# A change to a kernel

A Trainium2 kernel in raw Bass. Each change is traced through the code before it is run; then its result is given, and at the end why.

## The inputs

From the reference program:

~~~python
kernel_name = 'mk_decoder_preln_d4_seqx_r8_a0a6e4'
~~~

The reference program's inputs, by name, type and shape:

~~~text
x: float32 [16, 128, 128]
ctx_1024: float32 [16, 128, 128]
fside_SxS2_0: float32 [128, 128]
L0_attn_W_attn: float32 [128, 384]
L0_attn_W_proj: float32 [128, 128]
L0_xattn_ifgate_w: float32 [16, 384]
L0_xattn_ifgate_b: float32 [16]
L0_xattn_outnorm_w: float32 [128]
L0_ffn_w_gate: float32 [128, 8]
L0_ffn_w_noise: float32 [128, 8]
L0_ffn_Wd: float32 [8, 128, 64]
L0_ffn_bd: float32 [8, 64]
L0_ffn_Wu: float32 [8, 64, 128]
L0_ffn_bu: float32 [8, 128]
L1_attn_rotation_params: float32 [16, 8]
L1_attn_entangle_params: float32 [16, 8]
L1_xattn_ln_g: float32 [128]
L1_xattn_ln_b: float32 [128]
L1_xattn_cln_g: float32 [128]
L1_xattn_cln_b: float32 [128]
L1_xattn_Wq: float32 [128, 1024]
L1_xattn_Wkv: float32 [128, 128]
L1_xattn_Wo: float32 [1024, 128]
L1_xattn_Wff1: float32 [128, 1024]
L1_xattn_Wff2: float32 [512, 128]
L1_ffn_W1: float32 [512, 128]
L1_ffn_b1: float32 [512]
L1_ffn_W2: float32 [128, 512]
L1_ffn_b2: float32 [128]
L1_ffn_scale: float32 []
L2_attn_W_in: float32 [128, 512]
L2_attn_conv_w: float32 [256, 1, 4]
L2_attn_conv_b: float32 [256]
L2_attn_W_x: float32 [256, 96]
L2_attn_W_dt: float32 [64, 256]
L2_attn_b_dt: float32 [256]
L2_attn_A_log: float32 [256, 16]
L2_attn_D_param: float32 [256]
L2_attn_W_out: float32 [256, 128]
L2_xattn_W_q: float32 [128, 1024]
L2_xattn_W_k: float32 [128, 1024]
L2_xattn_W_v: float32 [128, 1024]
L2_xattn_W_out: float32 [1024, 128]
L2_xattn_b_out: float32 [128]
L2_ffn_w_gate: float32 [352, 128]
L2_ffn_w_up: float32 [352, 128]
L2_ffn_w_down: float32 [128, 352]
L3_attn_Wq: float32 [128, 512]
L3_attn_bq: float32 [512]
L3_attn_Wk: float32 [128, 512]
L3_attn_bk: float32 [512]
L3_attn_Wv: float32 [128, 512]
L3_attn_bv: float32 [512]
L3_attn_Wo: float32 [512, 128]
L3_attn_bo: float32 [128]
L3_attn_alpha: float32 [8, 64]
L3_attn_aug_param: float32 [1, 8, 64]
L3_attn_ln_scale: float32 [128]
L3_attn_ln_bias: float32 [128]
L3_xattn_w: float32 [1, 1, 128]
L3_xattn_u: float32 [1, 1, 128]
L3_ffn_gate_w: float32 [14, 128]
L3_ffn_w1: float32 [14, 128, 256]
L3_ffn_b1: float32 [14, 256]
L3_ffn_w2: float32 [14, 256, 128]
L3_ffn_b2: float32 [14, 128]
~~~

## The kernel

This version passes the check below. Parts that the changes do not touch are left out, as marked.

~~~python
from contextlib import ExitStack
import numpy as np
import concourse.bass as bass
from concourse import mybir
from concourse.alu_op_type import AluOpType as ALU
F32 = mybir.dt.float32
BF16 = mybir.dt.bfloat16
U32 = mybir.dt.uint32
I32 = mybir.dt.int32
ACT = mybir.ActivationFunctionType
AX = mybir.AxisListType
P = 128
NB = 16
D = 128
QUAD = 4
NQ = NB // QUAD
TOK = NB * P
QT = QUAD * P
# ... lines 19 to 21 left out
LAYOUT = {
    "const": dict(ident=(128, 128), mask_qk=(128, 128), mask_kq=(128, 128), decay=(128, 128),
                  heads=(128, 16), heads16=(128, 8), sel_e=(24, 512), low=(128, 84), rows3=(128, 32), pair16=(128, 2)),
    "l0_attn": dict(wq=(128, 128), wk=(128, 128), wv=(128, 128), wo=(128, 128)),
    "l0_mlstm": dict(wg=(128, 48), bias=(128, 2), gain=(128, 128)),
    "l0_moe": dict(wg=(128, 8), wd=(128, 512), bd=(128, 4), wu=(128, 512), bu=(24, 128)),
# ... lines 28 to 34 left out
    "l2_ffn": dict(wg=(128, 384), wu=(128, 384), wd=(128, 352)),
# ... lines 36 to 71 left out
        self.nc, self.G, self.tag, self.stack, self.sems = nc, G, tag, ExitStack(), []
# ... lines 73 to 106 left out
def row_stats(nc, s, src, eps, twice=False):
    HALF = NB // 2
# ... lines 109 to 123 left out
        both, apart, spread, apart2 = (small[:, n, bs] for n in range(4))
# ... lines 125 to 151 left out
def variances(nc, dve, own, done, G, bs, eps, twice, link=None):
    st, both, apart, spread = (G.st[:, bs], *(G.spread[:, n, bs] for n in range(3)))
# ... lines 154 to 162 left out
    nc.vector.tensor_scalar(G.rs[:, bs], apart, 1.0 / D, eps, ALU.mult, ALU.add).then_inc(done, 1)
def scales(nc, pool, own, done, G, bs, eps, twice):
    rs, rs2, var, neg_half = G.rs[:, bs], G.rs2[:, bs], G.var[:, bs], G.neg_half[:, bs]
    power = nc.gpsimd.tensor_tensor(rs, rs, neg_half, ALU.pow)
    if not twice:
        power.then_inc(done, 1)
# ... lines 169 to 175 left out
    nc.gpsimd.tensor_tensor(rs, rs, rs2, ALU.mult).then_inc(done, 1)
# ... lines 177 to 182 left out
    def __init__(self, nc, G, s, first=NB - QUAD, twice=False, eps=1e-5):
        self.nc, self.G, self.first, self.twice, self.eps = nc, G, first, twice, eps
# ... lines 185 to 187 left out
        G.begun = self
# ... lines 189 to 210 left out
class Rest:
    def __init__(self, nc, G, s, begun):
        self.nc, self.G, self.first, self.applied, self.twice, self.eps = nc, G, begun.first, begun.applied, begun.twice, begun.eps
# ... lines 214 to 221 left out
    def share(self, b, me):
        return (b % QUAD == QUAD - 1) == bool(me)
    def early(self, eng, ops, me, q=None):
        for b in range(self.applied, self.first):
            if self.share(b, me) and q in (None, b // QUAD):
                normal(ops, self.G, b).then_inc(self.normed[me], 1)
    def late(self, eng, ops, me, q=None):
        eng.wait_ge(self.scaled, 1)
        for b in range(self.first, NB):
            if self.share(b, me) and q in (None, b // QUAD):
                normal(ops, self.G, b).then_inc(self.normed[me], 1)
    def wait_normed(self, pe, q):
        for me in range(2):
            after(pe, self.normed[me], sum(self.share(b, me) for b in range(self.applied, QUAD * (q + 1))))
class Lead:
    def __init__(self, nc, G, s, weights, banks, gT=None, bT=None):
        self.nc, self.G, self.weights, self.banks, self.gT, self.bT = nc, G, weights, banks, gT, bT
        self.spent, G.spent = G.spent, []
        for handle in G.cleared:
            nc.release_semaphore(handle)
        G.cleared = []
        begun, G.begun = G.begun, None
# ... lines 244 to 251 left out
        nc, G = self.nc, self.G
# ... lines 253 to 258 left out
    def scalar(self, act, q):
        nc, G = self.nc, self.G
        act.wait_ge(self.turned, q + 1)
        dst, bank = G.xnT[:, q * QUAD:(q + 1) * QUAD, :], heads4(G.ps[:, self.banks[q], :])
# ... lines 263 to 268 left out
def layernorm(nc, G, tag, weights, src=None, outT=None, eps=1e-5, gT=None, bT=None, also=None, also_act=None,
              also_pool=None, also_pe=None, fetch=None, more=(), twice=False):
    outT = G.xnT if outT is None else outT
    begun = None
    if src is None:
        src, begun, G.begun = (lambda b: G.x[:, b, :]), G.begun, None
    first, G.started = not G.started, True
    spent, G.spent = G.spent, []
    for handle in G.cleared:
        nc.release_semaphore(handle)
    G.cleared = []
# ... lines 280 to 365 left out
def wide_attention(nc, G, cfg, gT=None, bT=None):
    U, DV, HALF = 2, 64, 4
    STEPS = NB * U
# ... lines 369 to 372 left out
    with Scope(nc, G, cfg.tag) as s:
# ... lines 374 to 386 left out
        (b_made, b_set, x_ready, p_made, q_set, k_set, v_set, scored, bias_added, maxed, exped, inverted, normed, turned,
         copied, summed, o_copied, out_made, added) = (s.sem(n) for n in (
             "b_made", "b_set", "x_ready", "p_made", "q_set", "k_set", "v_set", "scored", "bias_added", "maxed", "exped",
# ... lines 390 to 392 left out
        engine = {name: eng for name, _, _, _, eng in cfg.proj}
# ... lines 394 to 399 left out
        def due(D, late):
            found = [(name, D // U + ahead_of) for name, parity, late_, ahead_of, _ in cfg.proj if (parity, late_) == (D % U, late)]
            return [(name, b) for name, b in found if b < NB] if D < STEPS else []
        def finished(D):
            b = (D - 4) // U
            return b if D >= 4 and D % U == 0 and b < NB else None
        order = [(name, 0) for name in first]
        for D in range(STEPS + 3):
# ... lines 408 to 415 left out
        def wait_taken(eng, m):
# ... lines 417 to 421 left out
            elif name == "kv":
# ... lines 423 to 429 left out
        def _(pe):
            def project(name, b):
# ... lines 432 to 438 left out
                elif name[0] == "v":
                    c0 = 512 * int(name[1])
                    mm = nc.tensor.matmul(bank, cfg.kvT[:, b, :], cfg.w["v"][:, c0:c0 + 512], start=True, stop=True)
                else:
                    tokens = G.xnT if name[0] == "q" else cfg.kvT
# ... lines 444 to 448 left out
            def scores(D):
                b, u = D // U, D % U
                pe.wait_ge(q_set, U * b + u + 1)
                pe.wait_ge(k_set, U * b + u + 1 if own else b + 1)
                if cfg.bias:
                    after(pe, bias_added, 2 * D)
                else:
                    after(pe, exped, 2 * (D - 1))
# ... lines 457 to 469 left out
            def times_v(D):
                b, u = D // U, D % U
                pe.wait_ge(copied, 2 * D + 2)
                pe.wait_ge(v_set, U * b + u + 1 if own else b + 1)
# ... lines 474 to 486 left out
            def finish(b):
                pe.wait_ge(o_copied, U * (b + 1))
# ... lines 489 to 501 left out
            for D in range(STEPS + 3):
# ... lines 503 to 508 left out
                if D < STEPS:
                    scores(D)
                if 2 <= D < STEPS + 2:
                    times_v(D - 2)
                if 1 <= D < STEPS + 1:
# ... lines 514 to 518 left out
                if 1 <= D < STEPS + 1:
# ... lines 520 to 524 left out
        def take(eng, me, name, b):
# ... lines 526 to 530 left out
            if name[0] in "qk":
                after(eng, scored, U * (b - 1))
            if name[0] == "v" or name == "kv":
                after(eng, summed, U * (b - VS + 1))
# ... lines 535 to 537 left out
            elif name[0] == "v":
                c0 = 512 * int(name[1])
                copy(v_sb[:, b % VS, c0:c0 + 512], bank).then_inc(v_set, 1)
            elif name[0] == "q":
# ... lines 542 to 547 left out
        def _(act):
            def take_o(D):
                b, u = D // U, D % U
# ... lines 551 to 553 left out
            def exponentials(D, n):
# ... lines 555 to 561 left out
                ins.then_inc(exped, 1)
# ... lines 563 to 570 left out
            for D in range(STEPS + 2):
                if own and 2 <= D:
                    take_o(D - 2)
                if D < STEPS:
# ... lines 575 to 582 left out
                if D < STEPS:
# ... lines 584 to 591 left out
        def _(dve):
            def maximum(D, n):
                if n == 0:
                    dve.wait_ge(scored, D + 1)
                after(dve, exped, 2 * (D - 2) + n + 1)
                values = S_of(D, n)
                if cfg.bias:
                    values = biased[:, D % 2, n, :]
                    nc.vector.tensor_tensor(values, S_of(D, n), cfg.bias(D % U, n), ALU.add).then_inc(bias_added, 1)
# ... lines 601 to 606 left out
            def invert(D, n):
                dve.wait_ge(exped, 2 * D + n + 1)
                after(dve, normed, 2 * (D - 2) + n + 1)
                nc.vector.reciprocal(recip[:, D % 2, n, :], row_sum[:, D % 2, n, :]).then_inc(inverted, 1)
            def add(b):
                dve.wait_ge(out_made, b + 1)
                if cfg.b_out is not None and b % QUAD == 0:
                    dve.wait_ge(x_ready, b // QUAD + 1)
                nc.vector.tensor_tensor(G.x[:, b, :], G.x[:, b, :], ring("out", b)[:, 0:P], ALU.add).then_inc(added, 1)
                if ahead:
                    dve.wait_ge(added, b + 1)
                    ahead.stats(b)
# ... lines 619 to 626 left out
            for D in range(STEPS + 3):
                if D < U and cfg.bias_ready:
                    cfg.bias_ready(dve, D)
                if 1 <= D < STEPS + 1:
                    invert(D - 1, 1)
                if D < STEPS:
# ... lines 633 to 638 left out
                if 1 <= D < STEPS + 1:
# ... lines 640 to 642 left out
                if D < STEPS:
# ... lines 644 to 646 left out
                if 1 <= D < STEPS + 1:
# ... lines 648 to 654 left out
                if cfg.beside and D < STEPS:
# ... lines 656 to 658 left out
        def _(pool):
# ... lines 660 to 664 left out
            for D in range(STEPS):
# ... lines 666 to 671 left out
                if cfg.b_out is not None and D % (U * QUAD) == 1:
                    q = D // (U * QUAD)
                    x = G.x[:, q * QUAD:(q + 1) * QUAD, :]
                    nc.gpsimd.tensor_tensor(x, x, b_rows[:].unsqueeze(1).broadcast_to([P, QUAD, P]), ALU.add).then_inc(x_ready, 1)
                if ahead and D == U * ahead.first + 3:
                    ahead.scales(pool)
                if ahead and D > U * ahead.first + 3 and ahead.applied < ahead.first:
                    ahead.apply(pool, nc.gpsimd, 3)
def narrow_attention(nc, G, tag, w=None, q_scale=None, prepare=None):
    H, DH, U, VP = 16, 8, 2, 32
    SCALE = DH ** -0.5
    STEPS = NB * U
    projected = w is not None
# ... lines 685 to 688 left out
    first, G.started = not G.started, True
    with Scope(nc, G, tag) as s:
# ... lines 691 to 704 left out
        (masked, p_made, p_taken, q_set, v_set, k_ready, scored, maxed, exped, row_summed, row_inverted, evened, turned, copied, summed,
         o_copied, o_turned, inverted, normed, out_made, added, consts, rest_seen) = (s.sem(n) for n in (
             "masked", "p_made", "p_taken", "q_set", "v_set", "k_ready", "scored", "maxed", "exped", "row_summed", "row_inverted",
# ... lines 708 to 712 left out
        DONE = OUT_LAG + U * ahead.first
        Q, K, V, E = (slice(n * P, (n + 1) * P) for n in range(4))
        block = s.block()
        at = lambda t: (t // U, t % U)
# ... lines 717 to 728 left out
        def _(pe):
            def project(b):
# ... lines 731 to 733 left out
                tokens = G.xnT[:, b, :]
# ... lines 735 to 737 left out
            def scores(t):
# ... lines 739 to 742 left out
                after(pe, exped, t - 1)
# ... lines 744 to 752 left out
            def turn(t):
                if projected:
                    pe.wait_ge(evened, t + 1)
                else:
                    pe.wait_ge(exped, t + 1)
# ... lines 758 to 783 left out
            def finish(b):
# ... lines 785 to 790 left out
                else:
                    pe.wait_ge(o_copied, U * (b + 1))
# ... lines 793 to 797 left out
            if projected:
                for _ in range(6):
                    nc.tensor.matmul(G.ps[:, O_BANK, 0:P], G.c["ident"], G.c["decay"], start=True, stop=True)
# ... lines 801 to 809 left out
            for t in range(STEPS + OUT_LAG + 1):
                b, s_ = at(t)
                if t < STEPS:
# ... lines 813 to 821 left out
                if T_LAG <= t < STEPS + T_LAG:
# ... lines 823 to 825 left out
                if V_LAG <= t < STEPS + V_LAG:
# ... lines 827 to 830 left out
                if 0 <= v < STEPS and v % U == U - 1:
                    finish(v // U)
        @block.scalar
        def _(act):
            def take(b):
# ... lines 836 to 838 left out
                after(act, scored, U * (b - 1))
# ... lines 840 to 842 left out
                after(act, summed, U * (b - 3))
                heads = G.ps[:, X_BANK, V].rearrange("p (i j d) -> p j i d", i=4, j=4)
                nc.scalar.copy(v_heads[:, b % 4], heads).then_inc(p_taken, 1)
            def take_o(t):
                b, s_ = at(t)
                if projected:
                    if s_ == U - 1:
# ... lines 850 to 862 left out
            for t in range(STEPS + V_LAG + 1):
                b, s_ = at(t)
                if t < STEPS:
# ... lines 866 to 873 left out
                    ins.then_inc(exped, 1)
# ... lines 875 to 880 left out
                if V_LAG <= t < STEPS + V_LAG:
                    take_o(t - V_LAG)
        @block.vector
        def _(dve):
            def sums(t):
                dve.wait_ge(exped, t + 1)
# ... lines 887 to 900 left out
            def add(b):
                dve.wait_ge(out_made, b + 1)
                nc.vector.tensor_tensor(G.x[:, b, :], G.x[:, b, :], G.ps[:, X_BANK, E], ALU.add).then_inc(added, 1)
# ... lines 904 to 932 left out
            for t in range(STEPS + OUT_LAG + 1):
                b, s_ = at(t)
                if t < STEPS:
                    dve.wait_ge(scored, t + 1)
                    after(dve, exped, t - 1)
                    nc.vector.tensor_reduce(neg_max[:, t % 2, :], by_head(S_of(t), 8), AX.X, ALU.max, negate=True).then_inc(maxed, 1)
                if projected and 1 <= t < STEPS + 1:
                    sums(t - 1)
                if projected and t < 2:
                    lead.rest.late(dve, nc.vector, 0, t + 1 + t)
# ... lines 943 to 949 stand in the diff
                    dve.wait_ge(turned, v + 1)
                    after(dve, summed, v - 1)
                    if projected:
                        nc.vector.tensor_tensor(probsT[:, v % 2, :, :], by_head(T_all, 8),
                                                G.c["decay"].unsqueeze(1).broadcast_to([P, 8, P]), ALU.mult).then_inc(copied, 1)
                    else:
                        nc.vector.tensor_copy(probsT[:, v % 2, :, :], by_head(T_all, 8)).then_inc(copied, 1)
                v = t - OUT_LAG
# ... lines 958 to 963 stand in the diff
            def keys(b):
                if projected:
                    pool.wait_ge(q_set, b + 1)
                    source = k_sb[:, b % 2, :]
                else:
                    lead.wait(pool, b)
                    source = G.xnT[:, b, :]
                after(pool, scored, U * (b - 1))
# ... lines 972 to 975 left out
                if not projected:
                    after(pool, summed, U * (b - 3))
# ... lines 978 to 985 left out
            for t in range(STEPS + OUT_LAG + 1):
                b, s_ = at(t)
                if projected and 0 < t <= STEPS:
# ... lines 989 to 996 left out
                if t == (STEPS if projected else DONE):
# ... lines 998 to 1013 left out
class Wkv:
    SCANS, PIECES = 4, 8
    def __init__(self, nc, G, s):
        self.nc, self.G, self.w = nc, G, G.w["l3_rwkv"]
# ... lines 1018 to 1032 left out
        nc, G = self.nc, self.G
# ... lines 1034 to 1039 left out
        quad = slice(t // 4 * QUAD, (t // 4 + 1) * QUAD)
# ... lines 1041 to 1044 left out
    def decay(self, pool):
        nc, keep = self.nc, self.keep
        for rows in (self.ek, self.ekv):
            nc.gpsimd.memset(rows[:, :, 0:1], 0.0)
            nc.gpsimd.memset(rows[:, :, 1 + P:2 + P], 0.0)
        link = Link(pool, self.zeroed)
        link(nc.gpsimd.memset(keep[:], 0.0))
        link(nc.gpsimd.memset(keep[:, :, 1:1 + P], 1.0))
        pool.wait_ge(self.ew_set, 1)
        flat = keep[:].rearrange("p b t -> p (b t)")
        nc.gpsimd.tensor_scalar(flat, flat, self.ew[:, 0:1], None, ALU.mult)
    def gpsimd(self, pool, t, wait_keys):
        nc, G = self.nc, self.G
        if t == 0:
            self.decay(pool)
# ... lines 1060 to 1101 left out
        quad = slice(q * QUAD, (q + 1) * QUAD)
# ... lines 1103 to 1105 left out
        quad = slice(q * QUAD, (q + 1) * QUAD)
# ... lines 1107 to 1125 left out
def swiglu(nc, G, w, wkv):
    CH = 4
    LAST = NQ - 1
    OUT = 4, 5
    with Scope(nc, G, "swiglu") as s:
# ... lines 1131 to 1136 left out
        def _(pe):
            def up(n):
                q, c = n // CH, n % CH
                after(pe, multiplied, n - 1)
                for bank, chunk in ((2 * (c % 2), CH + c), (2 * (c % 2) + 1, c)):
                    mm = nc.tensor.matmul(G.ps[:, bank, :], w["wff1"][:, chunk * P:(chunk + 1) * P],
                                          G.xnT[:, q * QUAD:(q + 1) * QUAD, :], start=True, stop=True)
# ... lines 1144 to 1164 left out
        def _(dve):
            def add(q):
                dve.wait_ge(out_made, q + 1)
                x = G.x[:, q * QUAD:(q + 1) * QUAD, :]
                nc.vector.tensor_tensor(x, x, heads4(G.ps[:, OUT[q % 2], :]), ALU.add).then_inc(added, 1)
                dve.wait_ge(added, q + 1)
            for n in range(NQ * CH):
# ... lines 1172 to 1179 left out
                elif n < 6:
                    wkv.sum(dve, LAST, n - 4)
                elif 7 <= n < 7 + QUAD:
# ... lines 1183 to 1207 left out
        self.nc, self.G, self.w = nc, G, G.w["l2_mamba"]
# ... lines 1209 to 1220 left out
        nc, G = self.nc, self.G
# ... lines 1222 to 1224 left out
        nc, G, TAPS = self.nc, self.G, self.TAPS
# ... lines 1226 to 1231 left out
        nc, G = self.nc, self.G
# ... lines 1233 to 1236 left out
        nc, G, w, NS = self.nc, self.G, self.w, self.NS
# ... lines 1238 to 1253 left out
        nc, G = self.nc, self.G
# ... lines 1255 to 1266 left out
def l1_ffn(nc, G, kept):
# ... lines 1268 to 1270 left out
    with Scope(nc, G, "l1_ffn") as s:
# ... lines 1272 to 1295 left out
        def _(pool):
# ... lines 1297 to 1300 left out
            for q in range(NQ):
                pool.wait_ge(lead.stored, q + 1)
                quad = slice(q * QUAD, (q + 1) * QUAD)
                nc.gpsimd.tensor_tensor(even_at[:, quad, :].rearrange("p b (i r) -> p b i r", r=ROWS),
                                        along(G.xnT[:, quad, 9:24:2], [P, QUAD, 8, ROWS]),
                                        FOURS.rearrange("p (i r) -> p i r", r=ROWS).unsqueeze(1).broadcast_to([P, QUAD, 8, ROWS]), ALU.mult)\
                  .then_inc(placed, 1)
                for r in range(ROWS):
                    ins = nc.gpsimd.tensor_copy(odd_at[:, quad, r, r:r + 13:4], G.xnT[:, quad, 10:17:2])
# ... lines 1310 to 1315 left out
        def _(pe):
            def prepare(q):
# ... lines 1318 to 1322 left out
                for c in range(CH):
                    nc.tensor.matmul(near_ps[32 * c:32 * c + QUAD, :], G.xnT[:, quad, 2 + 2 * c], G.xnT[:, quad, :], start=True, stop=True)
                for c in range(CH):
                    mm = nc.tensor.matmul(even_ps[32 * c:32 * c + QUAD, :], G.xnT[:, quad, 1 + 2 * c], G.c["ident"], start=True, stop=True)
# ... lines 1327 to 1334 left out
            def up(q):
                for c in range(CH):
                    after(pe, gelued, CH * (q - 1) + c + 1)
                    nc.tensor.matmul(G.ps[:, c, :], w["w1"][:, c * P:(c + 1) * P], G.xnT[:, q * QUAD:(q + 1) * QUAD, :],
# ... lines 1339 to 1407 left out
            def add(q):
                dve.wait_ge(out_made, q + 1)
                dve.wait_ge(biased, q + 1)
                x = G.x[:, q * QUAD:(q + 1) * QUAD, :]
                nc.vector.tensor_tensor(x, x, heads4(G.ps[:, OUT[q % 2], :]), ALU.add).then_inc(added, 1)
# ... lines 1413 to 1474 left out
def top_two(nc, dve, own, G, logits, top8, work, gates, n, nb=NB, link=None):
# ... lines 1476 to 1496 left out
def l0_mlstm_and_moe(nc, G):
    wm = G.w["l0_moe"]
    E, CH = 8, 4
    w = G.w["l0_mlstm"]
    H, DH, CAP, EPS = 8, 16, 15.0, 5e-5
# ... lines 1502 to 1504 left out
    with Scope(nc, G, "l0_mlstm") as s:
# ... lines 1506 to 1520 left out
        decay = s.sb("decay", [P, 2, H, P])
# ... lines 1522 to 1527 left out
        (prepared, gates_made, gates_set, logs_set, own, own_pool, rows_set, floor_set, cols_turned,
         cols_set, spread, high_set, high_taken, split_set, q_ready, e_made, s_made, exped, multiplied, summed, o_copied,
         o_turned, o_read, squared, ms_set, rrms_set, evened, added, half_set) = (s.sem(n) for n in (
             "prepared", "gates_made", "gates_set", "logs_set", "own", "own_pool", "rows_set",
             "floor_set", "cols_turned", "cols_set", "spread", "high_set", "high_taken", "split_set", "q_ready",
             "e_made", "s_made", "exped", "multiplied", "summed", "o_copied", "o_turned", "o_read", "squared", "ms_set", "rrms_set",
# ... lines 1534 to 1548 left out
        (n_ready, n_scaled, n_normed, n_turned, n_stored, rated, less_set, less_exped, picked_set, gates_turned, gates_stored,
         m_blank, split3, made, relued, m_multiplied, out_made, m_added, c_normed, c_turned, c_stored) = (s.sem(n) for n in (
             "n_ready", "n_scaled", "n_normed", "n_turned", "n_stored", "rated", "less_set", "less_exped", "picked_set", "gates_turned",
# ... lines 1552 to 1554 left out
        def prepare(dve):
# ... lines 1556 to 1559 left out
            wg = w["wg"].rearrange("p (a g h) -> p a g h", a=3, g=2)
            fourfold = lambda a: a.unsqueeze(2).broadcast_to([P, 2, 4, H])
            steps = lambda a: a.rearrange("p g (k c) -> p g k c", c=40)[:, :, :, 0:H]
            nc.vector.tensor_copy(steps(wq[:]), fourfold(wg[:, 0, :, :]))
            nc.vector.tensor_tensor(steps(wkv[:]), fourfold(wg[:, 1, :, :]), fourfold(wg[:, 2, :, :]), ALU.add)
# ... lines 1565 to 1575 left out
            nc.vector.tensor_copy(thrice[:], G.c["ident"].rearrange("p (q k) -> p q k", q=NQ).unsqueeze(2)
                                  .broadcast_to([P, NQ, 3, 32]))
            for n in range(2):
                nc.vector.memset(minus[:, n, 0:32 * (n + 1)], 0.0)
        layernorm(nc, G, "l0_mlstm", "l0_mlstm", more=("ctxT", "ctx1", "l0_moe", "l1_xattn"), also=prepare)
        ahead = Ahead(nc, G, s)
# ... lines 1582 to 1588 stand in the diff
        def _(pe):
            for gate in (1, 0):
                for k in range(4):
                    for weights_of, tokens in ((wq, G.xnT), (wkv, G.ctxT)):
                        for j in range(4):
                            mm = nc.tensor.matmul(G.ps[32 * j:32 * j + 32, G_BANK[gate], 0:P], weights_of[:, gate, 32 * k:32 * k + 32], tokens[:, 4 * j + k, :],
                                                  start=k == 0 and weights_of is wq, stop=k == 3 and weights_of is wkv, skip_group_check=True)
                mm.then_inc(gates_made, 1)
# ... lines 1597 to 1602 stand in the diff
                                          q_pair[rows, b, :, :], start=True, stop=True)
                if b == NB - 2:
# ... lines 1605 to 1614 stand in the diff
                    nc.tensor.matmul(G.ps[:, R_BANK, :], G.ident_bf[:], G.mask_kq_bf[:].unsqueeze(1).broadcast_to([P, 4, P]),
                                     start=True, stop=True)
            score(0)
            pe.wait_ge(gates_set, 1)
            keep_clock(6)
# ... lines 1620 to 1638 left out
            def exponents(b):
                if b == 0:
                    pe.wait_ge(split_set, 2)
                after(pe, exped, b)
# ... lines 1643 to 1674 left out
            def turn_tokens(q):
                pe.wait_ge(n_normed, QUAD * (q + 1))
                pe.wait_ge(gates_stored, q)
                for j in range(QUAD):
                    mm = nc.tensor.transpose(G.ps[:, N_BANK, j * P:(j + 1) * P], G.xn[:, q * QUAD + j, :], G.c["ident"])
# ... lines 1680 to 1686 stand in the diff
            def turn_gates(q):
                pe.wait_ge(picked_set, q + 1)
                if q == 0:
                    pe.wait_ge(multiplied, NB)
                for j in range(QUAD):
# ... lines 1692 to 1694 left out
            def make(q, c):
                pe.wait_ge(n_stored, q + 1)
                pe.wait_ge(gates_stored, q + 1)
                if (q, c) == (0, 0):
                    pe.wait_ge(exped, NB)
# ... lines 1700 to 1702 left out
                nc.tensor.matmul(G.ps[:, bank, :], wm["wd"][:, c * P:(c + 1) * P], G.xnT[:, quad(q), :], start=True, stop=True)
                nc.tensor.matmul(G.ps[:, bank + 1, :], spread3[:, c * P:(c + 1) * P], gatesT3[:, q % 2, :], start=True, stop=True)\
                  .then_inc(made, 1)
            def give(q):
                pe.wait_ge(m_multiplied, CH * (q + 1))
                after(pe, m_added, q)
                for j in range(QUAD):
                    tok = slice(j * P, (j + 1) * P)
                    for c in range(CH):
                        nc.tensor.matmul(G.ps[:, Y_BANK, tok], gated[:, q % 2, c, tok], wm["wu"][:, c * P:(c + 1) * P],
# ... lines 1713 to 1720 left out
                for j in range(QUAD):
                    mm = nc.tensor.transpose(G.ps[:, C_BANK, j * P:(j + 1) * P], G.wkv[:, q * QUAD + j, :], G.c["ident"])
                mm.then_inc(c_turned, 1)
            for b in range(NB):
                exponents(b)
# ... lines 1726 to 1731 stand in the diff
            turn_gates(0)
            for q in range(NQ):
                make(q, 0)
                if q == 0:
                    turn(NB - 2)
# ... lines 1737 to 1742 left out
                if q + 1 < NQ:
                    rate(q + 1)
# ... lines 1745 to 1749 left out
        def _(act):
# ... lines 1751 to 1778 left out
            def take_tokens(q):
                act.wait_ge(n_turned, q)
                nc.scalar.copy(G.xnT[:, quad(q), :], heads4(G.ps[:, N_BANK, :])).then_inc(n_stored, 1)
            for b in range(NB):
                act.wait_ge(e_made, b + 1)
                after(act, multiplied, b - 1)
                nc.scalar.activation(decay[:, b % 2, :, :].rearrange("p (k h) t -> p k (h t)", k=2), G.ps[:, 0:2, :],
                                     ACT.Exp).then_inc(exped, 1)
# ... lines 1787 to 1790 left out
            def exponentials(q):
                act.wait_ge(less_set, q + 1)
# ... lines 1793 to 1798 left out
            def relu(q, c):
                act.wait_ge(made, CH * q + c + 1)
                after(act, m_multiplied, CH * q + c - 1)
                nc.scalar.activation(hidden[:, c % 2, :], G.ps[:, M_BANK[c % 2], :], ACT.Relu, bias=wm["bd"][:, c:c + 1])\
# ... lines 1803 to 1826 left out
        def _(dve):
# ... lines 1828 to 1869 left out
            def spreads(q):
                link.catch()
                variances(nc, dve, own, n_ready, G, quad(q), 1e-5, False, link)
            def normals(q):
                dve.wait_ge(n_scaled, q + 1)
# ... lines 1875 to 1884 stand in the diff
            def share(q):
                dve.wait_ge(less_exped, q + 1)
                link(nc.vector.tensor_tensor(gates[:], gates[:], weight[:], ALU.mult))
                link(nc.vector.tensor_reduce(total[:], gates[:], AX.X, ALU.add))
                link(nc.vector.reciprocal(total[:], total[:]))
                link(nc.vector.tensor_scalar(total[:], total[:], 0.5, None, ALU.mult))
                link(nc.vector.tensor_tensor(gates[:], gates[:], along(total[:], [P, QUAD, E]), ALU.mult))
                after(dve, gates_turned, q)
                for n in range(2):
                    link(nc.vector.tensor_copy(gates3[:, :, n, :], gates[:]))
                    link(nc.vector.tensor_tensor(gates[:], gates[:], gates3[:, :, n, :], ALU.subtract))
                nc.vector.tensor_copy(gates3[:, :, 2, :], gates[:]).then_inc(picked_set, 1)
# ... lines 1897 to 1900 left out
                  .then_inc(m_multiplied, 1)
            def add(q):
                dve.wait_ge(out_made, q + 1)
                nc.vector.tensor_tensor(G.x[:, quad(q), :], G.x[:, quad(q), :], heads4(G.ps[:, Y_BANK, :]), ALU.add).then_inc(m_added, 1)
                dve.wait_ge(m_added, q + 1)
# ... lines 1906 to 1917 stand in the diff
                dve.wait_ge(s_made, b + 1)
                after(dve, summed, b - 1)
# ... lines 1920 to 1934 stand in the diff
            normals(1)
            gate(0, 1)
            normalize(PAIRS - 1)
            moments(PAIRS - 2)
            gate(0, 2)
# ... lines 1940 to 1942 left out
            choose(1)
            close(PAIRS - 4)
            share(1)
            close(PAIRS - 3)
            spreads(2)
# ... lines 1948 to 1954 left out
            choose(2)
            close(PAIRS - 2)
            share(2)
            close(PAIRS - 1)
            spreads(3)
# ... lines 1960 to 1965 left out
            choose(3)
            for b in range(NB)[quad(0)]:
                ahead.stats(b)
            share(3)
# ... lines 1970 to 1984 left out
        def _(pool):
            nc.gpsimd.memset(minus_half[:], -0.5).then_inc(half_set, 1)
            for q in range(NQ):
# ... lines 1988 to 1992 left out
                nc.gpsimd.tensor_tensor(q_pair[:, quad(q), :, :], G.xnT[:, quad(q), :].unsqueeze(2).broadcast_to([P, QUAD, 2, P]),
# ... lines 1994 to 2020 left out
def l2_mamba(nc, G, kept):
# ... lines 2022 to 2026 left out
    LAST = NQ * NS - 1
# ... lines 2028 to 2033 left out
    with Scope(nc, G, "l2_mamba") as s:
# ... lines 2035 to 2070 left out
        def _(pe):
            def convolve(q, half, tap):
# ... lines 2073 to 2077 left out
                mm = nc.tensor.matmul(bank4(X_BANK[half])[:, :, back:], w_conv[:, half, tap, :],
                                      G.xnT[:, q * QUAD:(q + 1) * QUAD, 0:P - back], start=back == 0, stop=tap == 0)
                if tap == 0:
                    mm.then_inc(conv_made, 1)
            def z_branch(q, half):
# ... lines 2083 to 2086 left out
                nc.tensor.matmul(G.ps[:, X_BANK[half], :], w["w_in"][:, (2 + half) * P:(3 + half) * P],
                                 G.xnT[:, q * QUAD:(q + 1) * QUAD, :], start=True, stop=True).then_inc(z_made, 1)
# ... lines 2089 to 2094 left out
            def x_step(q):
                for half in range(2):
                    mm = nc.tensor.matmul(G.ps[:, XD_BANK, :], w["w_x"][:, half * P:(half + 1) * P], xc[:, half, :, :],
                                          start=half == 0, stop=half == 1)
                mm.then_inc(xd_made, 1)
# ... lines 2100 to 2154 left out
            x_step(0)
            take_high(0, 0)
            steps(0, 0)
            take_high(0, 1)
            steps(0, 1)
            spread_b(0)
            spread_c(0)
            for t in range(LAST + 1):
# ... lines 2163 to 2168 stand in the diff
                    add_state(t - 2, 0)
                if n >= 3 or (n == 0 and q > 0):
                    add_state(t - 2, 1)
                if t < LAST:
                    spread_c(t + 1)
# ... lines 2174 to 2186 left out
                if q + 1 < NQ:
                    if n in (4, 5, 8, 9):
                        first = {4: 0, 5: 2, 8: 4, 9: 6}[n]
                        convolve(q + 1, *order[first])
                        convolve(q + 1, *order[first + 1])
                    if n == 10:
# ... lines 2193 to 2199 stand in the diff
                    if n == 13:
                        take_high(q + 1, 1)
                        steps(q + 1, 1)
            for t, half in ((LAST - 1, 1), (LAST, 0), (LAST, 1)):
                add_state(t, half)
# ... lines 2205 to 2209 left out
        def _(act):
# ... lines 2211 to 2232 left out
            def take_xd(q):
                act.wait_ge(xd_made, q + 1)
                after(act, dt_made, 2 * q)
                after(act, out_made, 2 * (q - 1))
                nc.scalar.copy(xd, G.ps[:, XD_BANK, :]).then_inc(xd_copied, 1)
# ... lines 2238 to 2241 left out
            def decay(t, half):
                q, n = at(t)
                act.wait_ge(tanh_set, 2 * q + half + 1)
                after(act, (h0_set, h1_set)[half], t)
                nc.scalar.activation(bank4(DA_BANK[half])[:, :, 1:], th[:, q % 2, half, :, 1:], ACT.Exp,
                                     scale=a_scale[:, half, n:n + 1], bias=a_bias[:, half, n:n + 1]).then_inc((dA0_set, dA1_set)[half], 1)
            def copy_b(t):
                if both_on_dve(t):
                    return
                act.wait_ge(b_made, t + 1)
                after(act, dBx1_pool, pool_fed(t) - 1)
                nc.scalar.copy(b_sb[:, pool_fed(t) % 2, :, :], bank4(B_BANK)).then_inc(b_copied, 1)
# ... lines 2254 to 2263 left out
            take_xd(0)
            take_high(0, 1)
            tanh(0, 0)
            take_bc(0)
            tanh(0, 1)
            copy_b(0)
            act.wait_ge(zeroed, 1)
            decay(0, 0)
# ... lines 2272 to 2287 stand in the diff
                if n == 2:
                    branch_z(q, 1)
                    branch_z(q, 0)
                if q + 1 < NQ:
                    if n in (6, 9):
# ... lines 2293 to 2300 stand in the diff
        def _(dve):
            def step_size(q, half):
                dve.wait_ge(tanh_set, 2 * q + half + 1)
                nc.vector.scalar_tensor_tensor(dtx[:, q % 2, half, :, :], th[:, q % 2, half, :, :], MIDDLE / SPAN, xc[:, half, :, :],
                                               ALU.add, ALU.mult).then_inc((dtx0_set, dtx1_set)[half], 1)
# ... lines 2306 to 2330 left out
            def scan(t, half):
                if half == 0:
                    dve.wait_ge(dBx0_set, t + 1)
                elif both_on_dve(t):
# ... lines 2335 to 2350 left out
            def add(q):
                dve.wait_ge(out_made, 2 * (q + 1))
                x = G.x[:, q * QUAD:(q + 1) * QUAD, :]
                nc.vector.tensor_tensor(x, x, bank4(OUT_BANK), ALU.add).then_inc(added, 1)
# ... lines 2355 to 2426 left out
def fp4(nc, link, src, out, work, small, done):
# ... lines 2428 to 2440 left out
    v.tensor_tensor(out, blocks(scaled), along(scale, [P, n, FP4]), ALU.mult).then_inc(done, 1)
def l2_ffn_and_l3(nc, G):
    wf, w, we = G.w["l2_ffn"], G.w["l3_attn"], G.w["l3_moe"]
    I, IC = 352, [(0, 128), (128, 128), (256, 96)]
    H, DH, CH = 8, 64, 4
    E, EC = 14, 2
    LAST = NQ - 1
    with Scope(nc, G, "l23") as s:
# ... lines 2449 to 2459 left out
        x_step = h_step[:, 0:QT]
        xqT = s.sb("xqT", [P, QT])
        decay = s.sb("decay", [P, CH])
# ... lines 2463 to 2482 left out
        both, apart, spread, mean, ve, rs = (small[:, n, :] for n in range(6))
# ... lines 2484 to 2501 left out
        nothing = s.sb("nothing", [P, D])
# ... lines 2503 to 2525 left out
        (own, blank, dec_set, q_made, q_set, qk_set, s_made, s_copied, s_turned, shifted, exped, p_set, p_turned, p_copied,
         v_made, p_made, v_set, fed_set, aug_set, prod_set, o_set, out_made, out_copied, keep_set, var_ready, rstd, applied, added) = (s.sem(n) for n in (
             "own", "blank", "dec_set", "q_made", "q_set", "qk_set", "s_made", "s_copied", "s_turned", "shifted", "exped", "p_set",
# ... lines 2529 to 2533 left out
        (m_turned, m_copied, rated, less_max, e_exped, gates_set, gates_turned, gates_copied, h1_made, gelued, y_made, summed,
         bias_made, biased, finished, stored) = (s.sem(n) for n in (
             "m_turned", "m_copied", "rated", "less_max", "e_exped", "gates_set", "gates_turned", "gates_copied", "h1_made",
             "gelued", "y_made", "summed", "bias_made", "biased", "finished", "stored"))
        G.stored = True
# ... lines 2539 to 2555 left out
        quad = lambda q: slice(q * QUAD, (q + 1) * QUAD)
# ... lines 2557 to 2560 left out
        def _(sp):
            def load_rows(q):
                sp.wait_ge(scattered, 16 * 2 * QUAD * (q + 1))
                after(sp, rows_up, GROUPS * (q - 1))
                if q == 0:
                    sp.wait_ge(s_made, NQ)
# ... lines 2567 to 2597 left out
        def _(pe):
            def turn_weights():
                for n, rows_of in enumerate((wf["wg"], wf["wu"])):
# ... lines 2601 to 2681 left out
            def queries_keys(q):
                pe.wait_ge(t_copied, q + 1)
                after(pe, fed_set, CH * q)
                for c in range(CH):
# ... lines 2686 to 2690 left out
                    nc.tensor.matmul(G.ps[:, Q_BANK[c % 2], :], w["wq"][:, c * P:(c + 1) * P], G.xnT[:, quad(q), :], start=True, stop=True)
                    nc.tensor.matmul(G.ps[:, K_BANK[c % 2], :], w["wk"][:, c * P:(c + 1) * P], G.xnT[:, quad(q), :], start=True, stop=True)\
# ... lines 2693 to 2697 left out
            def attend(q):
                def v(c):
                    after(pe, fed_set, CH * q + max(c - 1, 0))
                    pe.wait_ge(q_set, CH * (q + 1))
                    nc.tensor.matmul(G.ps[:, V_BANK[c % 2], :], w["wv"][:, c * P:(c + 1) * P], G.xnT[:, quad(q), :], start=True, stop=True)\
# ... lines 2703 to 2710 left out
                mm.then_inc(s_made, 1)
# ... lines 2712 to 2721 left out
                else:
                    rate(0)
# ... lines 2724 to 2754 left out
            def rate(q):
                pe.wait_ge(m_copied, q + 1)
                after(pe, less_max, q)
                after(pe, biased, q - 1)
                if q == 0:
                    pe.wait_ge(G.loaded["l3_moe"], 16)
                for j in range(QUAD):
                    mm = nc.tensor.matmul(G.ps[:, B_BANK, j * E:(j + 1) * E], G.xnT[:, q * QUAD + j, :], we["gate"], start=True, stop=True)
                mm.then_inc(rated, 1)
# ... lines 2764 to 2843 left out
            rate(1)
# ... lines 2845 to 2850 left out
            for n in range(PAIRS * NQ):
# ... lines 2852 to 2862 left out
                if n in (6, 17):
                    rate(2 + n // 17)
# ... lines 2865 to 2869 left out
        def _(act):
# ... lines 2871 to 2885 left out
            def take_attended(q):
                act.wait_ge(t_turned, q + 1)
                nc.scalar.copy(G.xnT[:, quad(q), :], heads4(G.ps[:, N_BANK, :])).then_inc(t_copied, 1)
# ... lines 2889 to 2905 left out
            def attend(q):
# ... lines 2907 to 2910 left out
                act.wait_ge(s_made, q + 1)
# ... lines 2912 to 2916 left out
                nc.scalar.activation(probs[:], probs[:], ACT.Exp, scale=DH ** -0.5).then_inc(exped, 1)
# ... lines 2918 to 2939 left out
            def take_tokens(q):
                act.wait_ge(m_turned, q + 1)
                nc.scalar.copy(G.xnT[:, quad(q), :], heads4(G.ps[:, M_BANK, :])).then_inc(m_copied, 1)
# ... lines 2943 to 2950 left out
            def choose(q, m):
                if m == 0:
                    act.wait_ge(owners_set, q + 1)
                    act.reg_load(numbers, owners[0:1, q, :])
                after(act, y_made, PAIRS * (q - 1) + (FIXED + m) // 2 + 1)
                e = act.snap(numbers[m], min_val=0, max_val=E - 1)
                nc.scalar.copy(chosen[:, m, :], we["experts"][:, bass.ds(e * X, X)]).then_inc(chosen_set, 1)
# ... lines 2958 to 2966 left out
            nc.scalar.activation(decay[:], w["alpha"], ACT.Sigmoid).then_inc(dec_set, 1)
# ... lines 2968 to 2995 left out
            for n in range(PAIRS * NQ):
# ... lines 2997 to 3005 left out
                if n % PAIRS < MORE:
                    choose(n // PAIRS, n % PAIRS)
        @block.vector
        def _(dve):
            link = Link(dve, own)
            def constants():
                dve.wait_ge(dec_set, 1)
                dve.wait_ge(blank, 6)
                link(nc.vector.tensor_scalar(fresh[:], decay[:], -1.0, 1.0, ALU.mult, ALU.add))
                for c in range(CH):
                    link.note(nc.vector.tensor_scalar(keep[:, c, :, :], keep[:, c, :, :], decay[:, c:c + 1], None, ALU.mult))
# ... lines 3017 to 3034 left out
            def scale_up(out_, scaled, scale, done):
                nc.vector.tensor_tensor(out_, blocks(scaled), along(scale, [P, scale.shape[1], FP4]), ALU.mult).then_inc(done, 1)
            def round_x(f):
# ... lines 3038 to 3042 left out
                find_steps(x_scaled[:], x_step)
                add_steps(x_scaled[:], x_step)
                take_steps_off(x_scaled[:], x_step, x_evened)
# ... lines 3046 to 3065 left out
            def add_down(f):
# ... lines 3067 to 3069 left out
                spreads(f, t_ready)
# ... lines 3071 to 3091 left out
            def spreads(q, ready):
                for b in range(NB)[quad(q)]:
                    link.note(nc.vector.bn_stats(G.st[:, b, :, :].rearrange("p a c -> p (a c)"), G.x[:, b, :]))
                link.catch()
                variances(nc, dve, own, ready, G, quad(q), 1e-5, False, link)
            def attended_spreads(q):
                dve.wait_ge(added, q + 1)
                spreads(q, r_ready)
            def received_spreads(q):
                dve.wait_ge(r_added, q + 1)
                spreads(q, m_ready)
# ... lines 3103 to 3111 left out
            def shares(q):
                dve.wait_ge(exped, q + 1)
# ... lines 3114 to 3131 left out
            def below_max(q):
                dve.wait_ge(rated, q + 1)
# ... lines 3134 to 3538 left out
def program(nc, aps, out, sublayers=None):
    stack = ExitStack()
    with stack:
        G = State()
        def sb(name, shape, dt=F32):
            return stack.enter_context(nc.sbuf_tensor(name, shape, dt))
        G.x = sb("x", [P, NB, D])
        G.xn = sb("xn", [P, NB, D])
        G.xnT = sb("xnT", [P, NB, P])
        G.ctxT = sb("ctxT", [P, NB, P])
        G.ctx1_flat = sb("ctx1", [P, NB * 8 * 17 + 16])
        G.ctx1 = G.ctx1_flat[:, 0:NB * 8 * 17].rearrange("p (b k) -> p b k", b=NB)
        G.odd_at = G.ctx1_flat[:, 0:TOK]
        G.wkv = sb("wkv", [P, NB, P])
        G.wkv_rows = G.ctxT
        G.aps, G.out = aps, out
        G.st = sb("st", [P, NB, 2, 3])
        G.spread = sb("spread", [P, 3, NB])
        G.mean, G.rs, G.rs2, G.var, G.neg_half = (sb(name, [P, NB]) for name in ("mean", "rs", "rs2", "var", "neg_half"))
        G.ones = sb("ones", [P, 512])
        G.ident_bf = sb("ident_bf", [P, P], BF16)
        G.rows3_bf = sb("rows3_bf", [P, 32], BF16)
        G.mask_qk_bf = sb("mask_qk_bf", [P, P], BF16)
        G.mask_kq_bf = sb("mask_kq_bf", [P, P], BF16)
# ... lines 3563 to 3566 left out
        for group in LAYOUT:
# ... lines 3568 to 3571 left out
            elif group == "l3_moe":
# ... lines 3573 to 3576 left out
        G.c = G.w["const"]
        G.c["ones_row"] = G.ones[0:1, 0:P]
        G.ps = stack.enter_context(nc.psum_tensor("ps", [P, 8, 512], F32))
# ... lines 3580 to 3586 left out
def constants():
# ... lines 3588 to 3592 left out
    decay = np.where(back >= 0, values[np.clip(back, 0, P - 1)], 0.0)
# ... lines 3594 to 3602 left out
    return dict(ident=np.eye(P), mask_qk=later, mask_kq=later.T, decay=decay.T, heads=heads, heads16=heads16, sel_e=sel_e,
# ... lines 3604 to 3617 left out
def laid_out(a):
# ... lines 3619 to 3622 left out
    L["l0_mlstm"] = dict(wg=by_rows(gates.T), bias=np.tile(a["L0_xattn_ifgate_b"].reshape(2, 8), (1, NB)).T,
                         gain=np.broadcast_to(a["L0_xattn_outnorm_w"], (P, D)))
    L["l0_moe"] = dict(wg=a["L0_ffn_w_gate"], wd=a["L0_ffn_Wd"].transpose(1, 0, 2).reshape(D, 512),
# ... lines 3626 to 3643 left out
    L["l2_ffn"] = dict(wg=rows352(a["L2_ffn_w_gate"]), wu=rows352(a["L2_ffn_w_up"]), wd=a["L2_ffn_w_down"])
# ... lines 3645 to 3686 left out
~~~

## The check

Each version is built for the chip and then run in the instruction-level simulator with its race detector on. The run must end, and the outputs must be finite and agree with the reference within bounds. A version can fail by a data race, a semaphore race, a deadlock, NaN or inf, wrong values, a read of memory that it has not written, or a refusal by the build. The simulator fills memory that was never written with NaN and refuses most reads of bytes that still belong to an earlier tile.

## Change 1, to the kernel above

~~~diff
--- before.py
+++ after.py
@@ -943,7 +943,7 @@
                 if projected and t == 0:
                     lead.rest.late(dve, nc.vector, 0, 2)
                 done = t - OUT_LAG
-                if projected and 0 <= done < STEPS and done % U == U - 1:
+                if projected and t < STEPS and 0 <= done < STEPS and done % U == U - 1:
                     add(done // U)
                 if T_LAG <= t < STEPS + T_LAG:
                     v = t - T_LAG
@@ -958,6 +958,8 @@
                 if 0 <= v < STEPS and v % U == U - 1:
                     if not projected:
                         normalize(v // U)
+                    elif t >= STEPS:
+                        add(v // U)
                     seen(v // U)
         @block.gpsimd
         def _(pool):
@@ -1582,7 +1584,7 @@
         c_mean, c_rs, c_rstd, c_stats, c_scales = row_stats(nc, s, lambda b: context[:, b, :, :], 1e-5)
         E_BANK, S_BANK, O_BANK, R_BANK, G_BANK = (0, 1), (2, 3, 4, 5), 6, 7, (6, 7)
         M_BANK, Y_BANK, N_BANK, C_BANK = (0, 2), 4, 5, 7
-        l_at = lambda q: G.ps[:, 2 if q == 0 else 6, 2 * P:2 * P + QUAD * E]
+        l_at = lambda q: G.ps[:, 1 if q == 0 else 6, 2 * P:2 * P + QUAD * E]
         quad = lambda q: slice(q * QUAD, (q + 1) * QUAD)
         block = s.block()
         @block.tensor
@@ -1597,6 +1599,8 @@
             def score(b):
                 pe.wait_ge(q_ready, b // QUAD + 1)
                 after(pe, multiplied, b)
+                if b == NB - 1:
+                    pe.wait_ge(n_stored, 1)
                 for r in range(4):
                     rows = slice(32 * r, 32 * r + 32)
                     mm = nc.tensor.matmul(G.ps[:, S_BANK[r], 0:2 * P], G.ctxT[rows, b, :],
@@ -1605,10 +1609,6 @@
                     pe.wait_ge(n_normed, QUAD)
                     for j in range(QUAD):
                         mm = nc.tensor.transpose(G.ps[:, 4 + j // 2, (2 + j % 2) * P:(3 + j % 2) * P], G.xn[:, j, :], G.c["ident"])
-                if b == NB - 1:
-                    pe.wait_ge(n_stored, 1)
-                    for j in range(QUAD):
-                        mm = nc.tensor.matmul(l_at(0)[:, j * E:(j + 1) * E], G.xnT[:, j, :], wm["wg"], start=True, stop=True)
                 mm.then_inc(s_made, 1)
             def keep_clock(n):
                 for _ in range(n):
@@ -1680,7 +1680,10 @@
                 mm.then_inc(n_turned, 1)
             def rate(q):
                 pe.wait_ge(n_stored, q + 1)
-                pe.wait_ge(less_set, q)
+                if q == 0:
+                    pe.wait_ge(exped, NB)
+                else:
+                    pe.wait_ge(less_set, q)
                 for j in range(QUAD):
                     mm = nc.tensor.matmul(l_at(q)[:, j * E:(j + 1) * E], G.xnT[:, q * QUAD + j, :], wm["wg"], start=True, stop=True)
                 mm.then_inc(rated, 1)
@@ -1726,6 +1729,8 @@
                 if b > 0:
                     times_v(b - 1)
                     score(b)
+                if b == NB - 1:
+                    rate(0)
                 if b > 1:
                     turn(b - 2)
             times_v(NB - 1)
@@ -1875,10 +1880,7 @@
                 for b in range(NB)[quad(q)]:
                     normal(nc.vector, G, b).then_inc(n_normed, 1)
             def choose(q):
-                if q == 0:
-                    dve.wait_ge(s_made, NB)
-                else:
-                    dve.wait_ge(rated, q)
+                dve.wait_ge(rated, q + 1)
                 link(nc.vector.tensor_copy(logits[:].rearrange("p b e -> p (b e)"), l_at(q)))
                 top_two(nc, dve, own, G, logits[:], top8[:], work[:], gates[:], E, QUAD, link)
                 nc.vector.tensor_tensor(less[:], logits[:], along(top8[:, :, 0], [P, QUAD, E]), ALU.subtract).then_inc(less_set, 1)
@@ -1906,12 +1908,6 @@
             for b in range(NB):
                 if b == NB - 3:
                     normals(0)
-                if b == NB - 2:
-                    dve.wait_ge(s_made, b + 1)
-                    nc.vector.tensor_copy(G.xnT[:, quad(0), :].rearrange("p (n b) t -> p n (b t)", n=2), G.ps[:, 4:6, 2 * P:4 * P])\
-                      .then_inc(n_stored, 1)
-                if b == NB - 1:
-                    choose(0)
                 if b >= 4 and b % 2 == 0:
                     normalize((b - 4) // 2)
                 dve.wait_ge(exped, b + 1)
@@ -1920,15 +1916,21 @@
                 nc.vector.tensor_tensor(weights[:, b % 2, :, :].rearrange("p (r i) t -> p r (i t)", r=4), G.ps[:, 2:6, 0:2 * P],
                                         decay[:, b % 2, :, :].rearrange("p (r i) t -> p r (i t)", r=4), ALU.mult)\
                   .then_inc(multiplied, 1)
+                if b == NB - 4:
+                    spreads(0)
+                if b == NB - 2:
+                    nc.vector.tensor_copy(G.xnT[:, quad(0), :].rearrange("p (n b) t -> p n (b t)", n=2), G.ps[:, 4:6, 2 * P:4 * P])\
+                      .then_inc(n_stored, 1)
+                if b == NB - 1:
+                    choose(0)
                 if b >= 5 and b % 2 == 1:
                     moments((b - 5) // 2)
+                if b == NB - 1:
+                    share(0)
                 if b >= 9 and b % 2 == 1:
                     close((b - 9) // 2)
-                if b == 11:
-                    spreads(0)
                 if b > 1:
                     normal_context(b - 2)
-            share(0)
             spreads(1)
             normalize(PAIRS - 2)
             gate(0, 0)
@@ -2163,6 +2165,8 @@
                 q, n = at(t)
                 if t < LAST:
                     spread_b(t + 1)
+                if n == 12 and q + 1 < NQ:
+                    x_step(q + 1)
                 if t < 2:
                     lead.tensor(pe, 2 + t)
                 if n == 3:
@@ -2193,7 +2197,6 @@
                         x_bc(q + 1, 1)
                     if n == 11:
                         x_bc(q + 1, 0)
-                        x_step(q + 1)
                     if n == 12:
                         take_high(q + 1, 0)
                         steps(q + 1, 0)
@@ -2272,16 +2275,18 @@
             copy_c(0)
             for t in range(LAST + 1):
                 q, n = at(t)
+                if t < LAST:
+                    copy_b(t + 1)
+                decay(t, 1)
                 if q + 1 < NQ:
                     if n in (12, 13):
                         take_high(q + 1, n - 12)
                     if n == 14:
                         take_bc(q + 1)
                 if t < LAST:
-                    copy_b(t + 1)
-                decay(t, 1)
-                if t < LAST:
                     decay(t + 1, 0)
+                    if n == 12 and q + 1 < NQ:
+                        take_xd(q + 1)
                     copy_c(t + 1)
                 if t < 2:
                     lead.scalar(act, 2 + t)
@@ -2293,8 +2298,6 @@
                         branch_x(q + 1, {6: 1, 9: 0}[n])
                     if n in (7, 9):
                         tangent_x({7: 1, 9: 0}[n])
-                    if n == 11:
-                        take_xd(q + 1)
                     if n in (12, 13):
                         tanh(q + 1, n - 12)
         @block.vector
~~~

### Trace

1. Hunks in order.
   - narrow_attention, DVE: for `t >= STEPS`, `add` moves behind the `probsT` copy. It touches the E columns of X_BANK, `added` and `copied`.
   - l0: `l_at(0)` moves from bank 2 to bank 1, columns 256:288.
   - `score(15)` waits `n_stored` 1 before its matmuls and loses its logit matmuls.
   - `rate(0)` is new. It waits `n_stored` 1 and `exped` 16 and increments `rated`. It is called after `score(15)`.
   - `choose(q)` waits `rated` q+1.
   - DVE: the xnT copy follows multiply 14, `choose(0)` follows multiply 15, `spreads(0)` moves from b=11 to b=12, and `share(0)` moves ahead of `close(3)`.
   - l2_mamba, PE: `x_step(q+1)` moves from n=11 to the head of n=12.
   - l2_mamba, ACT: `copy_b` and `decay(t,1)` move ahead of `take_high`/`take_bc`. `take_xd(q+1)` moves from n=11 to n=12, after `decay(t+1,0)`.

2. Is any `add` lost or doubled in narrow_attention? STEPS is 32. With t<32 the first form runs for odd `t-OUT_LAG`. With t>=32 the second form runs for odd `v = t - OUT_LAG` inside `0 <= v < STEPS`. The split is exact, and `seen(v//U)` still follows its `add`. The unprojected path keeps `normalize`. The copy waits `turned` and `summed`. PE runs its turn section and times-v section before `finish(v // U)` in a trip, so the copy does not need this trip's `out_made`. The waits inside `finish` are left out. No printed line makes PE read `copied` as proof of an add.

3. Is bank 1 free when `rate(0)` writes it? `exponents(15)` fills banks 0 and 1, and ACT reads `G.ps[:, 0:2, :]` with `.then_inc(exped, 1)`. The new `pe.wait_ge(exped, NB)` needs all 16 reads. No later `exponents` call exists. `start=True` clears written-bits over bank 1, where no accumulation remains open. This write is ordered.

4. What next overwrites bank 1 while DVE may be reading it? M_BANK is (0, 2), so `make(0,0)` writes banks 0 and 1. It waits `gates_stored` 1, and before it `turn_gates(0)` waits `picked_set` 1, which `share(0)` raises after `choose(0)`. Between them PE has `turn(13)` and `times_v(15)`. The loop already runs both kinds beside exponents that fill banks 0 and 1, and their own destinations are not printed. The collision rule of the Trainium skill's PSUM page (two engines, one bank and quadrant) is met by `rated` on one side and `picked_set` on the other.

5. Do the transposed tokens survive in banks 4 and 5? `score(14)` puts them in columns 256:512 before `mm.then_inc(s_made, 1)` (15). DVE at b=14 waits `s_made` 15, multiplies, then copies columns 256:512 with `n_stored`. `score(15)` would write columns 0:256 of the same banks, but `pe.wait_ge(n_stored, 1)` now stands before its first matmul. The intervening `turn(12)`, `exponents(15)` and `times_v(14)` use banks 7, 0/1 and 6. Nothing overlaps.

6. Does the order form a cycle? At b=15:
   - PE: `exponents(15)`, `times_v(14)`, `score(15)` (multiplied 15, n_stored 1), `rate(0)` (exped 16), `turn(13)`.
   - ACT: exped 16 needs e_made 16 and multiplied 14.
   - DVE: exped 16, s_made 16, summed 14, multiply 16, then `choose(0)` on `rated` 1.
   
   Multiply 15 and the token copy both come in DVE's trip 14, so PE can reach `rate(0)`. `rate(0)` asks nothing of DVE's trip 15. The chain is open.

7. Counts of `rated`: formerly only quads 1 to 3 raised it, giving `rated` q. Now quads 0 to 3 do, giving 1 to 4, which matches q+1. `rate(1)` still waits `less_set` 1 before bank 6. `s_made` still reaches 16. Its last increment rides on the r=3 score matmul, and the tensor engine completes matmuls in order.

8. Could `share(0)` hang inside the loop? It waits `less_exped` 1 from ACT's `exponentials(0)`. In ACT, `def exponentials(q)` stands after `for b in range(NB)`, so its call cannot be inside that loop. It comes after exped 16, and the loop never waits for `less_set`. The other waits ahead of that call are left out. On DVE only `close(3)` and `normal_context(13)` moved behind `share(0)`. `normalize(6)` already stood behind it. No printed ACT line consumes either moved product before `exponentials(0)`.

9. `spreads(0)` reads the G.st statistics of blocks 0..3, the pairs of `close(0)` at b=9 and `close(1)` at b=11. Trip 12 is after both. `normals(0)` at b=13 waits `n_scaled` 1, which Pool can raise once `n_ready` is set in trip 12. `moments(4)` still follows `normals(0)`, and `moments(3)` precedes it, as before. Pool's order is left out.

10. mamba PE at n=12: `x_step` has no wait of its own and reads `xc`, so its producers must already be awaited. `x_bc(q+1,1)` and `x_bc(q+1,0)` at n=10 and 11 stand before it in PE order, as they did. ACT's `branch_x` calls are at n=6 and 9, and the next quad's are a whole quad later. XD_BANK is written one trip later, and its reader waits `xd_made` q+2.

11. mamba ACT at n=12: the order is `copy_b(t+1)`, `decay(t,1)`, `take_high(q+1,0)`, `decay(t+1,0)`, `take_xd(q+1)`, later `tanh(q+1,0)`. Does ACT's `take_high(q+1,0)` need something that waits `xd_copied`? If PE's `take_high(q+1,0)` waited for the copied xd and ACT's waited for PE's, ACT would block ahead of its own `take_xd`, which is a hang. Both bodies are left out.

12. Evidence from startup: ACT prints `take_xd(0)`, `take_high(0, 1)`, `tanh(0, 0)`. No `take_high(0, 0)` follows `take_xd(0)`, though the loop gives ACT both halves. Either it stands before `take_xd(0)`, which makes it independent of xd, or another engine does it. The first reading matches the new loop order exactly: high 0, xd, tanh 0, high 1, tanh 1. It does not prove it. `tanh(q+1,0)`, which needs the step sizes, does stand behind `take_xd`.

13. Do the other ACT waits at n=12 close? `copy_b(t+1)` needs `b_made` t+2 from `spread_b(t+1)`, PE's first act of the trip. `decay(t+1,0)` needs `h0_set` t+1 from DVE's `scan(t,0)`, whose inputs are already issued. `take_xd` needs `xd_made` from `x_step`, placed before PE's waits on later ACT work, and `out_made` 2q, which belongs to an earlier quad. `copy_c(t+1)` comes after `take_xd`, and `x_step` does not depend on it. At n=13 the next halves follow. At n=14 `take_bc(q+1)` comes after `copy_b` of t+1, still this quad's data (n=15), and quad q+1's first `spread_b` is issued at n=15.

14. Weighing: no race appears in the printed lines. The riskiest new access is `rate(0)` writing bank 1, closed by `pe.wait_ge(exped, NB)` before it and by `picked_set`/`gates_stored` before `make(0,0)`. The remaining doubt is a hang in mamba at n=12 through the unseen `take_high`, which startup evidence speaks against. The forecast is a pass, with a deadlock as the main alternative.

Verdict before the run: it passes the check (chance of passing: 66 in 100).

### Result

The version passed the check.

## Why change 1 passed

A near version failed with a data race:

~~~text
PsumBankConflict: PSUM bank conflict (core 0): PE WRITE(ps) and the earlier DVE READ(ps) both use PSUM bank 4, partitions 0-31, and nothing orders them: the earlier instruction is DVE instruction #357 and engine PE is only synchronized with DVE instructions through #356.
Prior Instruction I-3749 : DVE TensorCopy out=[dt.float32@xnT_set:[[2048, 128], [1, 512]]] in=[dt.float32@ps_set+2304:[[4096, 128], [512, 2], [1, 256]]]  update:S[l0_mlstm_n_stored]++1
[cut]
~~~

From that version to this one:

~~~diff
--- before.py
+++ after.py
@@ -1600,4 +1600,6 @@
                 pe.wait_ge(q_ready, b // QUAD + 1)
                 after(pe, multiplied, b)
+                if b == NB - 1:
+                    pe.wait_ge(n_stored, 1)
                 for r in range(4):
                     rows = slice(32 * r, 32 * r + 32)
~~~

The place where this change could most easily break is `score(15)`. Its matmuls write banks 2 to 5, columns 0:256. The new DVE order reads columns 256:512 of banks 4 and 5 for `G.xnT` after trip 14's multiply. `after(pe, multiplied, b)` with b=15 is met by that multiply, one DVE instruction before the copy. Only `if b == NB - 1: pe.wait_ge(n_stored, 1)`, placed before the r loop, covers the copy.

The near version lacks exactly those two lines. Its message names a DVE TensorCopy that reads `ps` at +2304, which is 4·512 + 256, and updates `n_stored`. PE is synchronized through #356, likely the multiply, while the copy is #357. The PE instruction is not named; it is likely the r=2 matmul of `score(15)`, since `S_BANK[2]` is 4.

Before the change the copy stood ahead of trip 14's multiply, so `multiplied` 15 covered it. Disjoint columns do not help: the message gives the conflict by bank and partitions, and the Trainium skill's PSUM page counts by bank and quadrant.

The logits in bank 1 are held by `pe.wait_ge(exped, NB)` before `rate(0)`, and by `rated` before `choose(0)`.

On a chip. No chip run of this version is shown, and a pass in the simulator leaves that open.

The trace in hindsight. The forecast was right. Step 5 decided it: it placed the copy after trip 14's multiply and closed the bank 4 and 5 access with `pe.wait_ge(n_stored, 1)`. Step 14 ranked `rate(0)` in bank 1 as riskiest, whereas the near run failed in bank 4.

Step 12 is false in "matches the new loop order exactly". Startup prints `take_xd(0)`, `take_high(0, 1)`, `tanh(0, 0)`. The loop runs `tanh(q+1, 0)` at n=12, before `take_high(q+1, 1)` at n=13.

Steps 11 and 12 rested on the left-out `take_high` bodies; the pass settles that doubt for the simulated run, as it does the unseen waits in steps 2, 8 and 9.

To carry over. When a PSUM read moves behind the instruction whose semaphore the next matmul waits on, recount what that wait now covers and make sure that the moved read is covered, as by a wait on it or on a later compute instruction of its engine, before a matmul writes its bank and quadrant, even in other columns.
